# A change to a kernel

A Trainium2 kernel in raw Bass for eight cores. Each change is traced through the code before it is run; then its result is given, and at the end why.

## The inputs

From the reference program:

~~~python
kernel_name = 'mk_seq_postln_d1_jaxref_1024_abcb57'
def setup_inputs(seed: int = 0):
    np.random.seed(seed)
    _w = jnp.asarray
    def _L0_attn_setup():
        import jax, jax.numpy as jnp
        import numpy as np
        NUM_HEADS = 16
        HIDDEN = 1024
        ATTN_DIM = 64
        HEAD_OUT = 64
        OUT_DIM = 1024
        BATCH, SEQ = (2, 2048)
        def _split_heads(y, h):
            b, s, _ = y.shape
            return y.reshape(b, s, h, -1).transpose(0, 2, 1, 3)
        key = jax.random.key(seed)
        ks = jax.random.split(key, 9)
        s_in = 1.0 / np.sqrt(HIDDEN)
        s_o = 1.0 / np.sqrt(NUM_HEADS * HEAD_OUT)
        return {'x': jax.random.normal(ks[0], (BATCH, SEQ, HIDDEN), dtype=jnp.float32), 'Wq': jax.random.uniform(ks[1], (HIDDEN, NUM_HEADS * ATTN_DIM), jnp.float32, -s_in, s_in), 'bq': jax.random.uniform(ks[2], (NUM_HEADS * ATTN_DIM,), jnp.float32, -s_in, s_in), 'Wk': jax.random.uniform(ks[3], (HIDDEN, NUM_HEADS * ATTN_DIM), jnp.float32, -s_in, s_in), 'bk': jax.random.uniform(ks[4], (NUM_HEADS * ATTN_DIM,), jnp.float32, -s_in, s_in), 'Wv': jax.random.uniform(ks[5], (HIDDEN, NUM_HEADS * HEAD_OUT), jnp.float32, -s_in, s_in), 'bv': jax.random.uniform(ks[6], (HIDDEN, NUM_HEADS * HEAD_OUT)[1:], jnp.float32, -s_in, s_in), 'Wo': jax.random.uniform(ks[7], (NUM_HEADS * HEAD_OUT, OUT_DIM), jnp.float32, -s_o, s_o), 'bo': jax.random.uniform(ks[8], (OUT_DIM,), jnp.float32, -s_o, s_o)}
    _L0_attn_in = _L0_attn_setup()
    def _L0_ffn_setup():
        import jax, jax.numpy as jnp
        import numpy as np
        N_EMBD = 1024
        N_STATE = 4096
        key = jax.random.key(seed)
        k_x, k_w1, k_b1, k_w2, k_b2 = jax.random.split(key, 5)
        x = jax.random.normal(k_x, (4, 2048, N_EMBD), dtype=jnp.float32)
        w1 = jax.random.normal(k_w1, (N_EMBD, N_STATE), dtype=jnp.float32) * (1.0 / np.sqrt(N_EMBD))
        b1 = jax.random.normal(k_b1, (N_STATE,), dtype=jnp.float32) * 0.02
        w2 = jax.random.normal(k_w2, (N_STATE, N_EMBD), dtype=jnp.float32) * (1.0 / np.sqrt(N_STATE))
        b2 = jax.random.normal(k_b2, (N_EMBD,), dtype=jnp.float32) * 0.02
        return {'x': x, 'w1': w1, 'b1': b1, 'w2': w2, 'b2': b2}
    _L0_ffn_in = _L0_ffn_setup()
    _d = {
        "L0_attn_x": _L0_attn_in["x"],
        "L0_attn_Wq": _L0_attn_in["Wq"],
        "L0_attn_bq": _L0_attn_in["bq"],
        "L0_attn_Wk": _L0_attn_in["Wk"],
        "L0_attn_bk": _L0_attn_in["bk"],
        "L0_attn_Wv": _L0_attn_in["Wv"],
        "L0_attn_bv": _L0_attn_in["bv"],
        "L0_attn_Wo": _L0_attn_in["Wo"],
        "L0_attn_bo": _L0_attn_in["bo"],
        "L0_ffn_w1": _L0_ffn_in["w1"],
        "L0_ffn_b1": _L0_ffn_in["b1"],
        "L0_ffn_w2": _L0_ffn_in["w2"],
        "L0_ffn_b2": _L0_ffn_in["b2"],
    }
    _x0 = _d["L0_attn_x"]
    _d["L0_attn_x"] = jax.random.normal(jax.random.fold_in(jax.random.key(seed), 1), (8, 4096, 1024), dtype=_x0.dtype)
    del _x0
    return _d
~~~

## The kernel

This version passes the check below. Parts that the changes do not touch are left out, as marked.

~~~python
import numpy as np
from contextlib import ExitStack
import concourse.bass as bass
import concourse.mybir as mybir
from concourse.bass_utils import run_bass_kernel_spmd
F32 = mybir.dt.float32
BF16 = mybir.dt.bfloat16
AF = mybir.ActivationFunctionType
ALU = mybir.AluOpType
AXX = mybir.AxisListType.X
S = 4096
E = 1024
NP = 8
NQ = 8
NHC = 32
NDS = 16
ND = NQ * NP * NDS
NES = 8
NW = 10
NWB = 96
VW = 32 * 192
# ... lines 22 to 38 stand in the diff
def split(J):
    if J >= ND or J % NDS == 0:
        return False
    if J < 2 * KG - 2:
        return True
# ... lines 44 to 52 stand in the diff
        seq += [(1, h - LAG), (1, h - LAG + 1), (0, h), (0, h + 1)]
    return seq + [(1, h) for h in range(NHC - LAG, NHC)]
F2_SEQ = f2_order()
F2_ENDS = (F2_SEQ.index((0, NHC - 1)) + 1, 64)
def fill_bank(J, i):
    if J < 2 * KG - 2:
# ... lines 59 to 66 stand in the diff
def same_bank(J0, J1):
    return bool({fill_bank(J0, 2), fill_bank(J0, 3)} & {fill_bank(J1, 0), fill_bank(J1, 1)})
CHUNKS = ([("x", 0, i) for i in range(2)] + [("q", 0, i) for i in range(4)]
          + [("v", 0, i) for i in range(4)] + [("x", st, i) for st in (1, 2, 3) for i in range(2)]
          + [("k", 0, i) for i in range(4)] + [("x", st, i) for st in (4, 5, 6, 7) for i in range(2)])
ACT_CASTS = {-1: (0, 2), 1: (4,), 3: (6,), 5: (8,), 7: (10,), 9: (12,), 11: (14,), 13: (16,),
             15: (18,), 17: (20,), 19: (22,), 21: (24,), 23: (26,)}
DVE_CASTS = {-1: (1, 3, 5, 7), 1: (9,), 4: (11,), 7: (13,), 9: (15,), 11: (17,), 13: (19,),
             15: (21,), 17: (23,), 19: (25,), 21: (27,)}
NST = 4
def build():
    nc = bass.Bass("TRN2", target_bir_lowering=False)
    def dram_in(name, shape):
        return nc.dram_tensor(name, shape, F32, kind="ExternalInput").ap()
    x_d = dram_in("x", [S, E])
    xt_d = dram_in("xt", [NQ * 128, 8 * 512])
# ... lines 83 to 90 left out
    w1_d = dram_in("w1", [NHC * 128, 1024])
    b1_d = dram_in("b1", [128, NHC])
# ... lines 93 to 95 left out
    y_d = nc.dram_tensor("y", [S, E], F32, kind="ExternalOutput").ap()
    def scratch(name, shape):
        return nc.dram_tensor(name, shape, BF16, kind="Internal").ap()
    q_d = scratch("q_scr", [NQ * 128, S])
    k_d = scratch("k_scr", [NP * 128, S])
    v_d = scratch("v_scr", [NP * 128, VW])
    w1s_d = scratch("w1_scr", [NHC * 128, 1024])
    w2s_d = scratch("w2_scr", [2 * 16 * 128, 1024])
    with ExitStack() as st0:
        def SB(*a):
            return st0.enter_context(nc.sbuf_tensor(*a))
# ... lines 107 to 115 left out
        v_out = [sem("v_out0"), sem("v_out1")]
# ... lines 117 to 120 left out
        pe_v, dve_v = sem("pe_v"), sem("dve_v")
# ... lines 122 to 124 left out
        ld_v = [sem("ld_v0"), sem("ld_v1")]
        ld_q = [sem(f"ld_q{i}") for i in range(NP)]
# ... lines 127 to 131 left out
        pe_fill, dve_fill = sem("pe_fill"), sem("dve_fill")
        ld_h = [sem("ld_h0"), sem("ld_h1")]
        gp_bo, gp_b2 = sem("gp_bo"), sem("gp_b2")
        dve_st, dve_agg, act_ln, act_rs = sem("dve_st"), sem("dve_agg"), sem("act_ln"), sem("act_rs")
        dve_h1b, gp_h1, dve_y = sem("dve_h1b"), sem("gp_h1"), sem("dve_y")
        ld_w = [sem(f"ld_w{i}") for i in range(NW)]
        pe_w2, act_gelu = sem("pe_w2"), sem("act_gelu")
        out_y = [sem("out_y0"), sem("out_y1")]
        eps_pp = SB("eps_pp", [128, 1], F32)
        idb = SB("idb", [128, 128], BF16)
        bq_pp = SB("bq_pp", [128, 8], F32)
        bk_pp = SB("bk_pp", [128, 8], F32)
        kap_pp = SB("kap_pp", [128, 8], F32)
        b1_pp = SB("b1_pp", [128, NHC], F32)
# ... lines 146 to 152 stand in the diff
        bo_bc = SB("bo_bc", [128, E], F32)
        b2_bc = SB("b2_bc", [128, E], F32)
        q_sb = SB("q_sb", [128, NP * 512], BF16)
        with ExitStack() as stA:
            def SBA(*a):
                return stA.enter_context(nc.sbuf_tensor(*a))
            xst = [SBA(f"xst{i}", [128, 2048], F32) for i in range(NST)]
            wv_sb = SBA("wv_sb", [128, 8 * E], BF16)
            wq_sb = SBA("wq_sb", [128, 8 * E], BF16)
            vst = [SBA(f"vst{i}", [128, VW], BF16) for i in range(2)]
            qst = [SBA(f"qst{i}", [128, S], BF16) for i in range(2)]
            bv_bc = SBA("bv_bc", [128, E], F32)
            xT = SBA("xT", [128, NQ * 8 * 512], BF16)
            wk_sb = SBA("wk_sb", [128, 8 * E], BF16)
        k_sb = [SB(f"k_sb{i}", [128, S], BF16) for i in range(2)]
        w_lo = [SB(f"w_sb{i}", [128, 1024], BF16) for i in range(6)]
        raw_sb = [SB(f"raw_sb{i}", [128, 512], F32) for i in range(2)]
        dd_sb = SB("dd_sb", [128, 512], F32)
        o_sb = [SB(f"o_sb{i}", [128, S], BF16) for i in range(2)]
        wo_sb = SB("wo_sb", [128, 8 * E], BF16)
        es_sb = [SB(f"es_sb{i}", [128, 1024], BF16) for i in range(NES)]
        v_sb = [SB(f"v_sb{i}", [128, VW], BF16) for i in range(2)]
        h_sb = [[SB(f"h_sb{i}_{t}", [128, E], F32) for t in range(4)] for i in range(2)]
        h1b_sb = [SB(f"h1b_sb{i}", [128, E], BF16) for i in range(2)]
        h1T_sb = SB("h1T_sb", [128, 8 * 512], BF16)
        hT_sb = SB("hT_sb", [128, NHC * 512], BF16)
        w_sb = w_lo + [SB(f"w_sb{i}", [128, 1024], BF16) for i in range(6, NW)]
        ps_s = [PS("ps_s0", [128, 1024], F32), PS("ps_s1", [128, 1024], F32)]
        ps_od = [PS("ps_od0", [128, 512], F32), PS("ps_od1", [128, 512], F32)]
        pf = [PS("pf0", [128, 512], F32), PS("pf1", [128, 512], F32)]
        qbank = [ps_s[i // 2][:, (i % 2) * 512:(i % 2 + 1) * 512] for i in range(4)]
        vbank = [ps_od[0], ps_od[1], pf[0], pf[1]]
        def block_starts(J):
            if J >= 128 + START and (J - START) % 128 == 0:
                return J // 128 - 1
            return None
        def cast_views(i):
            kind, st, n = CHUNKS[i]
            if kind == "x":
                c0 = st * 4096 + n * 2048
                return xT[:, c0:c0 + 2048], xst[i % NST][:]
# ... lines 194 to 196 left out
        def wait_chunk(e, kind, st, n):
            i = CHUNKS.index((kind, st, n))
            e.wait_ge((act_cast, dve_cast)[i % 2], i // 2 + 1)
        def pe_stage_a(e):
            for st in range(NQ):
# ... lines 202 to 215 left out
                for half in range(2):
                    for j in range(4):
                        n = st * 8 + half * 4 + j
                        if st == 0 and j == 0:
                            wait_chunk(e, "v", 0, 2 * half)
                            wait_chunk(e, "v", 0, 2 * half + 1)
                        if n >= 4:
                            e.wait_ge(dve_v, n - 3)
                        for cc in range(8):
                            x0 = (st * 8 + cc) * 512 + j * 128
                            m = e.matmul(vbank[n % 4][:], xT[:, x0:x0 + 128],
                                         wv_sb[:, cc * E + half * 512: cc * E + (half + 1) * 512],
# ... lines 228 to 239 left out
            for st in range(NQ):
# ... lines 241 to 256 left out
        def pe_part(J, part):
            if split(J):
                return part
            return "all" if part == "lo" else None
        def pe_mm(e, out, lhsT, rhs, part, start, stop):
            r = ROWS[part]
            if part == "all":
                return e.matmul(out, lhsT, rhs, start=start, stop=stop)
            return e.matmul(out, lhsT[r, :], rhs[r, :], start=start and part == "hi",
                            stop=stop and part == "lo", tile_position=(r.start, 0))
        def pe_kproj(e, J, part, i):
            part = "all" if J < 0 else pe_part(J, part)
            if part is None:
# ... lines 270 to 273 left out
            if cc == 0 and n >= 2 and part != "lo":
                e.wait_ge(dve_fill, n - 1)
            m = pe_mm(e, pf[n % 2][:],
# ... lines 277 to 279 left out
            if cc == 7 and part != "hi":
                m.then_inc(pe_fill, 1)
        def pe_scores(e, g):
            pair, kc = g // 32, g % 32
            qc, p = pair // NP, pair % NP
            if kc == 0:
                if qc:
                    e.wait_ge(ld_k[p % 2], 16 * ((pair - NP) // 2 + 1))
                    e.wait_ge(ld_q[p], 16 * qc)
                elif p:
                    e.wait_ge(dve_fill, 8 * p)
# ... lines 291 to 294 left out
                             start=True, stop=True, tile_position=(hh * 64, 0))
                if g >= 2 and hh == 0:
                    m.wait_op(act_exp, g - 1, "sem-ge")
            m.then_inc(pe_s, 1)
        def pe_values(e, j, part, i):
            pair, dj = j // NDS, j % NDS
            b = pair % 2
            hh, g = i // 2, 2 * j + i % 2
            kc = g % 32
            if part != "hi":
# ... lines 305 to 311 stand in the diff
            r = ROWS[part]
            vals = v_sb[b][r, v0:v0 + 128]
            probs = es_sb[g % NES][r, hh * 512:(hh + 1) * 512]
            if part == "all":
                m = e.matmul(ps_od[hh][:], vals, probs, start=(kc == 0), stop=(kc == 31))
            else:
                m = e.matmul(ps_od[hh][:], vals, probs, start=(kc == 0 and part == "lo"),
                             stop=(kc == 31 and part == "hi"), tile_position=(r.start, 0))
            if part == "lo" and i % 2:
                m.then_inc(pe_lo, 1)
            elif part == "hi" and i == 1:
                m.then_inc(pe_hi, 1)
            elif part != "lo" and i == 3:
                m.then_inc(pe_pv, 1)
            elif part == "all" and i == 1 and dj == NDS - 1:
                m.then_inc(pe_o, 1)
            return m
        def pe_bank(e, n):
            e.wait_ge(dve_fill, n - 1)
        def pe_f2_waits(e, pq, q4, i):
# ... lines 332 to 344 stand in the diff
                    gi = tt * 2 + half
                    for cc in range(8):
                        u = gi * 8 + cc + 1
                        part = pe_part(128 * (pq + 1) + START + due(u), which)
                        while k < 5 * due(u):
# ... lines 350 to 356 stand in the diff
                        while k < slot(u):
                            yield
                            k += 1
                        if part is None:
                            continue
                        m = pe_mm(e, pf[gi % 2][:],
                                  o_sb[pq % 2][:, cc * 512 + tt * 128: cc * 512 + (tt + 1) * 128],
                                  wo_sb[:, cc * E + half * 512: cc * E + (half + 1) * 512],
# ... lines 365 to 370 stand in the diff
                    yield
# ... lines 372 to 378 stand in the diff
                tb = pf[gi % 2][:].bitcast(BF16)
                for cc in range(8):
                    m = e.transpose(tb[:, cc * 128:(cc + 1) * 128],
                                    h1b_sb[tt % 2][:, cc * 128:(cc + 1) * 128], idb[:])
                m.then_inc(pe_fill, 1)
            for hc in range(NHC):
                gi = G_F1 + hc
                n = NWB * pq + hc
                for cc in range(8):
                    u = U_F1 + hc * 8 + cc + 1
                    part = pe_part(128 * (pq + 1) + START + due(u), which)
                    while k < 5 * due(u):
# ... lines 391 to 400 stand in the diff
                    if part is None:
                        continue
                    m = pe_mm(e, pf[gi % 2][:], w_sb[n % NW][:, cc * 128:(cc + 1) * 128],
# ... lines 404 to 435 stand in the diff
            n = 0
            for J in range(ND + 1):
                pq = block_starts(J - 1)
                if pq is not None:
                    second.append(pe_post(e, pq, "lo"))
                for post in second:
                    next(post, None)
                if J < ND:
                    pe_scores(e, 2 * J)
                values = J >= 2 and split(J - 1)
                for i in range(4):
                    if values and i % 2 == 0:
                        m = pe_values(e, J - 2, "hi", i)
                        late = i == 2 or same_bank(J - 1, J - 1)
                        m.wait_op(pe_lo, 2 * n if late else 2 * n - 1, "sem-ge")
                    if 1 <= J <= 2 * KG - 2:
                        pe_kproj(e, J - 1, "lo", i)
                    for post in second:
                        next(post, None)
                    if values and i % 2:
                        pe_values(e, J - 2, "hi", i)
                pq = block_starts(J)
                if pq is not None:
                    first.append(pe_post(e, pq, "hi"))
                for post in first:
                    next(post, None)
                if J < ND:
                    pe_scores(e, 2 * J + 1)
                part = "lo" if split(J) else "all"
                for i in range(4):
# ... lines 466 to 472 left out
                    if J < 2 * KG - 2:
                        pe_kproj(e, J, "hi", i)
                    for post in first:
                        next(post, None)
# ... lines 477 to 479 left out
            for post in second + [pe_post(e, NQ - 1, "lo")]:
                for _ in post:
# ... lines 482 to 487 left out
        def act_stage_a(e):
            act_casts(e, -1)
            e.wait_ge(ld_c, 16 * 6)
            for st in range(NQ):
# ... lines 492 to 496 left out
                    dst = qst[st % 2] if st else q_sb
                    e.activation(dst[:, fc * 512:(fc + 1) * 512], qbank[n % 4], AF.Identity,
                                 bias=bq_pp[:, fc:fc + 1]).then_inc(act_q, 1)
                    act_casts(e, n)
        def act_exps(e, g):
            if g == 0:
                e.wait_ge(v_out[0], 64)
                e.wait_ge(v_out[1], 64)
            if g >= NES:
                e.wait_ge(pe_pv, (g - NES) // 2 + 1)
# ... lines 507 to 513 stand in the diff
                         AF.Ln, bias=eps_pp[:, 0:1]).then_inc(act_ln, 1)
            e.wait_ge(act_ln, n + 1)
# ... lines 516 to 543 stand in the diff
            for J in range(ND + 1):
                if J < ND:
                    act_exps(e, 2 * J)
                pq = block_starts(J - 1)
                if pq is not None:
                    posts.append(act_post(e, pq))
                for post in posts:
                    next(post, None)
                if J < ND:
                    act_exps(e, 2 * J + 1)
            for post in posts + [act_post(e, NQ - 1)]:
                for _ in post:
# ... lines 556 to 561 left out
        def dve_sums(e, st):
            wait_chunk(e, "x", st, 0)
            wait_chunk(e, "x", st, 1)
            e.reduce_sum(xpart[:, st * 8:(st + 1) * 8],
                         bass.AP(xT, st * 4096, [[NQ * 4096, 128], [512, 8], [1, 512]]),
                         axis=AXX).then_inc(dve_xsum, 1)
            if st == NQ - 1:
                e.wait_ge(dve_xsum, NQ)
                e.reduce_sum(xmean[:], bass.AP(xpart, 0, [[NQ * 8, 128], [1, 8], [8, NQ]]),
# ... lines 571 to 574 left out
        def dve_stage_a(e):
# ... lines 576 to 580 left out
            for st in range(NQ):
                if st >= 2:
                    e.wait_ge(v_out[st % 2], 16 * (st // 2))
                for half in range(2):
                    for j in range(4):
                        n = st * 8 + half * 4 + j
                        e.wait_ge(pe_v, n + 1)
                        e.tensor_tensor(
                            bass.AP(vst[st % 2], half * 4 * 768 + j * 192,
                                    [[VW, 128], [768, 4], [128, 2], [1, 64]]),
                            bass.AP(vbank[n % 4], 0, [[512, 128], [128, 4], [64, 2], [1, 64]]),
                            bass.AP(bv_bc, half * 512, [[E, 128], [128, 4], [64, 2], [1, 64]]),
                            ALU.add).then_inc(dve_v, 1)
# ... lines 594 to 597 left out
            e.tensor_tensor(kap_pp[:], ps_s[0][:, 0:8], bk_pp[:], ALU.add).then_inc(dve_kap, 1)
            e.wait_ge(dve_kap, 1)
            for st in range(NQ):
                e.wait_ge(pe_k0, st + 1)
                e.tensor_scalar(k_sb[0][:, st * 512:(st + 1) * 512], vbank[st % 4][:],
                                bk_pp[:, 0:1], kap_pp[:, 0:1],
                                ALU.add, ALU.subtract).then_inc(dve_k0, 1)
        def dve_kproj(e, n):
# ... lines 606 to 608 left out
            e.wait_ge(pe_fill, n + 1)
            e.tensor_scalar(k_sb[p % 2][:, st * 512:(st + 1) * 512], pf[n % 2][:],
                            bk_pp[:, p:p + 1], kap_pp[:, p:p + 1],
                            ALU.add, ALU.subtract).then_inc(dve_fill, 1)
        def dve_normalize(e, J):
            pair, dj = J // NDS - 1, J % NDS
            if pair < 0 or dj > 2:
                return
            qc, p = pair // NP, pair % NP
            if dj == 0:
                if pair:
                    e.wait_ge(dve_norm, 2 * pair)
                e.wait_ge(pe_o, pair + 1)
                e.tensor_copy(raw_sb[0][:], ps_od[0][:]).then_inc(dve_raw, 1)
                e.wait_ge(pe_pv, NDS * (pair + 1))
                e.tensor_copy(raw_sb[1][:], ps_od[1][:]).then_inc(dve_raw, 1)
                return
            if dj == 1:
                e.wait_ge(dve_raw, 2 * pair + 2)
                e.tensor_copy(dd_sb[0:64, :], raw_sb[0][64:128, :]).then_inc(dve_dd, 1)
                e.tensor_copy(dd_sb[64:128, :], raw_sb[1][0:64, :]).then_inc(dve_dd, 1)
            half = slice((dj - 1) * 256, dj * 256)
            e.wait_ge(dve_dd, 2 * pair + 2)
# ... lines 632 to 638 stand in the diff
                    e.tensor_tensor(o_sb[qc % 2][rows, p * 512:(p + 1) * 512], raw_sb[hh][rows, :],
# ... lines 640 to 695 stand in the diff
                    l += 1
                dve_transposed(e, pq, tt)
# ... lines 698 to 735 stand in the diff
            for J in range(ND + 3):
                dve_normalize(e, J)
                if J <= 2 * KG - 2 and J % 2 == 0:
                    dve_kproj(e, J // 2)
                pq = block_starts(J - 1)
                if pq is not None:
                    posts.append(dve_post(e, pq))
                for post in posts:
                    next(post, None)
            for post in posts + [dve_post(e, NQ - 1)]:
                for _ in post:
                    pass
        def sp_stage_a(e):
            for i, (kind, st, n) in enumerate(CHUNKS):
# ... lines 750 to 756 left out
                    src = bass.AP(w.tensor, n * 256, [[E, 128], [128 * E, 8], [1, 256]])
                    dst = bass.AP(xst[i % NST], 0, [[2048, 128], [256, 8], [1, 256]])
                e.dma_start(dst, src).then_inc(ld_st[i % NST], 16)
                if i == 3:
                    sp_constants(e)
        def sp_constants(e):
            for src, dst in ((bq_d, bq_pp), (bk_d, bk_pp), (b1_d, b1_pp)):
                e.dma_start(dst[:], src).then_inc(ld_c, 16)
            for src, dst in ((bv_d, bv_bc), (bo_d, bo_bc), (b2_d, b2_bc)):
# ... lines 766 to 777 stand in the diff
            qc, p = pair // NP, pair % NP
            if J % NDS == 0:
                if pair:
                    e.wait_ge(pe_pv, NDS * pair)
                if qc == 0:
                    if p:
                        e.wait_ge(dve_fill, 8 * p)
                    else:
                        e.wait_ge(dve_k0, 8)
                    e.dma_start(k_d[p * 128:(p + 1) * 128, :], k_sb[p % 2][:]).then_inc(k_out[p % 2], 16)
                if pair + 1 < NQ * NP:
                    sp_load_v(e, pair + 1)
                    p1 = (pair + 1) % NP
                    if pair + 1 >= NP:
                        e.wait_ge(k_out[p1 % 2], 16 * (p1 // 2 + 1))
                        e.dma_start(k_sb[p1 % 2][:], k_d[p1 * 128:(p1 + 1) * 128, :]).then_inc(ld_k[p1 % 2], 16)
                if 1 <= pair and (pair - 1) // NP + 1 < NQ:
                    qn, p0 = (pair - 1) // NP + 1, (pair - 1) % NP
                    e.dma_start(q_sb[:, p0 * 512:(p0 + 1) * 512],
                                q_d[qn * 128:(qn + 1) * 128, p0 * 512:(p0 + 1) * 512],
                                ).then_inc(ld_q[p0], 16)
            if J % 128 == 113:
                if qc == 0:
                    e.wait_ge(pe_fill, KG)
                if qc >= 2:
                    e.wait_ge(out_y[qc % 2], 64 * (qc // 2))
                for tt in range(4):
                    t0 = qc * 512 + tt * 128
# ... lines 806 to 818 stand in the diff
            posts = []
            for J in range(ND + 1):
                if J < ND:
                    sp_attention(e, J)
                pq = block_starts(J - 1)
                if pq is not None:
                    posts.append(sp_post(e, pq))
                for post in posts:
                    next(post, None)
            for post in posts + [sp_post(e, NQ - 1)]:
                for _ in post:
                    pass
            e.wait_ge(out_y[0], 64 * 4)
            e.wait_ge(out_y[1], 64 * 4)
        def gp_stage_a(e):
            e.dma_start(idb[:], id_d).then_inc(ld_id, 16)
            for st in range(NQ):
# ... lines 836 to 840 left out
                e.dma_start(
                    bass.AP(v_d.tensor, st * 768, [[VW, 128], [128 * VW, NP], [1, 768]]),
                    bass.AP(vst[st % 2], 0, [[VW, 128], [768, NP], [1, 768]]),
                ).then_inc(v_out[st % 2], 16)
            e.wait_ge(pe_q, 64)
            e.dma_start(bass.AP(wo_sb, 0, [[8 * E, 128], [E, 8], [1, E]]),
                        bass.AP(wo_d.tensor, 0, [[E, 128], [128 * E, 8], [1, E]]),
                        ).then_inc(ld_wo, 16)
        def gp_cast(e, i):
            src, dst, signal = (w1_d, w1s_d, cast_w1) if i < 16 else (w2_d, w2s_d, cast_w2)
            r0 = (i % 16) * 256
            e.dma_start(dst[r0:r0 + 256, :], src[r0:r0 + 256, :]).then_inc(signal, 16)
        def gp_load_w(e, n):
            if n >= NW:
# ... lines 855 to 863 stand in the diff
            if c < NHC:
                src = w1s_d[c * 128:(c + 1) * 128, :]
            else:
# ... lines 867 to 880 stand in the diff
            e.tensor_tensor(h[:], h[:], bo_bc[:], ALU.add).then_inc(gp_bo, 1)
        def gp_residual(e, pq, tt):
            h = h_sb[pq % 2][tt]
            n = 4 * pq + tt + 1
            e.wait_ge(dve_h1b, n)
            e.tensor_scalar(h[:], h[:], mv_sb[:, 2 * tt:2 * tt + 1], rs_sb[:, tt:tt + 1],
                            ALU.subtract, ALU.mult).then_inc(gp_h1, 1)
# ... lines 888 to 902 stand in the diff
            posts = []
            for J in range(ND + 1):
                if J < 96 and J % 3 == 0:
                    gp_cast(e, J // 3)
                    e.wait_ge(pe_pv, J + 1)
                if J == 120:
                    e.wait_ge(cast_w1, 16 * 16)
                    e.wait_ge(cast_w2, 16 * 16)
                if J < ND and 121 <= J % 128 <= 124:
                    gp_add_bo(e, J // 128, J % 128 - 121)
                pq = block_starts(J - 1)
                if pq is not None:
                    posts.append(gp_post(e, pq))
                for post in posts:
                    next(post, None)
            for post in posts + [gp_post(e, NQ - 1)]:
                for _ in post:
                    pass
        with nc.Block() as block:
            @block.tensor
            def _(eng):
                pe_program(eng)
            @block.scalar
            def _(eng):
                act_program(eng)
            @block.vector
            def _(eng):
                dve_program(eng)
            @block.sync
            def _(eng):
                sp_program(eng)
            @block.gpsimd
            def _(eng):
# ... lines 936 to 938 left out
def kernel(L0_attn_x, L0_attn_Wq, L0_attn_bq, L0_attn_Wk, L0_attn_bk,
# ... lines 940 to 945 left out
    xt = lambda a: f(a.reshape(NQ, 512, 8, 128).transpose(0, 3, 2, 1).reshape(NQ * 128, 4096))
    w1 = f(f(L0_ffn_w1).reshape(8, 128, NHC, 128).transpose(2, 1, 0, 3).reshape(NHC * 128, 1024))
# ... lines 948 to 959 left out
~~~

## The check

Each version is built for the chip and then run in the instruction-level simulator with its race detector on. The run must end, and the outputs must be finite and agree with the reference within bounds. A version can fail by a data race, a semaphore race, a deadlock, NaN or inf, wrong values, a read of memory that it has not written, or a refusal by the build. The simulator fills memory that was never written with NaN and refuses most reads of bytes that still belong to an earlier tile.

## Change 1, to the kernel above

~~~diff
--- before.py
+++ after.py
@@ -22,17 +22,17 @@
 LAG = 4
 EPS = 1e-5
 SCALE = 0.125
-U_T, U_F1, U_F2, U_END = 64, 80, 336, 592
-QUOTA = [4] * 16 + [0, 0] + [4] * 4 + [0] + [4] * 48 + [64, 4, 4, 36] + [4] * 53
-L_GELU = (71, 74)
+U_D, U_T, U_F1, U_F2, U_END = 64, 128, 144, 400, 592
+QUOTA = [4] * 36 + [0] + [4] * 48 + [64, 4, 4, 28] + [4] * 39
+L_GELU = (85, 88)
 START = 4
 KG = 7 * 8
 NG = 52
-G_T, G_F1, G_F2 = 8, 12, 44
+G_D, G_T, G_F1, G_F2 = 8, 10, 14, 46
 CUM = [sum(QUOTA[:i + 1]) for i in range(len(QUOTA))]
 ROWS = {"lo": slice(0, 64), "hi": slice(64, 128), "all": slice(0, 128)}
 def due(u):
-    return next(i for i, c in enumerate(CUM) if c >= u)
+    return next((i for i, c in enumerate(CUM) if c >= u), len(QUOTA))
 def slot(u):
     l = due(u)
     return 5 * l + 1 + min(u - 1 - (CUM[l - 1] if l else 0), 3)
@@ -44,9 +44,24 @@
     if J < 128 + START:
         return False
     l = (J - START) % 128
+    if J < 256 + START and U_D < CUM[l] <= U_T:
+        return False
     return QUOTA[l] == 4 and not U_T < CUM[l] <= U_F1
-def group_base(pq):
-    return KG + NG * pq
+def group(pq, gi):
+    return KG + NG * pq + gi - (2 if pq or gi >= G_D else 0)
+def f2_place(pq, q4):
+    if q4 < 3:
+        return pq, U_F2 + 64 * q4, G_F2 + 2 * q4
+    if pq < NQ - 1:
+        return pq + 1, U_D, G_D
+    return pq, U_END, NG
+def f2_group(pq, q4, ab):
+    b, _, gi = f2_place(pq, q4)
+    return group(b, gi + ab)
+def rs_index(pq, which, tp):
+    if which == 0:
+        return 4 * pq + tp - (1 if pq else 0)
+    return 4 * pq + 2 if tp == 0 else min(4 * pq + 5, 4 * NQ - 1)
 def f2_order():
     seq = [(0, h) for h in range(LAG)]
     for h in range(LAG, NHC, 2):
@@ -59,8 +74,10 @@
         return (J // 2 + 1) % 2
     l = (J - START) % 128
     u = CUM[l - 1] + i
+    if u < U_D:
+        return (u // 8) % 2
     if u < U_T:
-        return (u // 8) % 2
+        return F2_SEQ[u - U_D][0]
     if u < U_F2:
         return (G_F1 + (u - U_F1) // 8) % 2
     return F2_SEQ[(u - U_F2) % 64][0]
@@ -146,7 +163,7 @@
         xpart = SB("xpart", [128, NQ * 8], F32)
         xmean = SB("xmean", [128, 8], F32)
         xmean_b = SB("xmean_b", [128, 8], BF16)
-        st_sb = SB("st_sb", [128, 4 * 12], F32)
+        st_sb = SB("st_sb", [128, 8 * 12], F32)
         mv_sb = SB("mv_sb", [128, 8 * 2], F32)
         lnv_sb = SB("lnv_sb", [128, 8], F32)
         rs_sb = SB("rs_sb", [128, 8], F32)
@@ -305,7 +322,7 @@
                 if j == ND - 1 and i == 0:
                     e.wait_ge(act_exp, 2 * ND)
                 if dj == 0 and i == 0:
-                    e.wait_ge(ld_v[b], 16 * (pair // 2 + 1))
+                    e.wait_ge(ld_v[b], 16 * (pair // 2 + 1 + (b == 0)))
                 if dj == 0 and pair and i % 2 == 0:
                     e.wait_ge(dve_raw, 2 * (pair - 1) + hh + 1)
             v0 = kc * 192 + hh * 64
@@ -332,13 +349,39 @@
             for ab, hc in F2_SEQ[i:i + 4]:
                 n = NWB * pq + NHC + q4 * 16 + hc // 2
                 if hc == 0:
-                    pe_bank(e, group_base(pq) + G_F2 + 2 * q4 + ab)
+                    pe_bank(e, f2_group(pq, q4, ab))
                 if ab == 0 and hc % 2 == 0:
                     e.wait_ge(ld_w[n % NW], 16 * (n // NW + 1))
                 if q4 == 0 and ab == 0 and hc in (0, 24):
                     e.wait_ge(act_gelu, 2 * pq + 1 + hc // 24)
+        def pe_f2(e, pq, q4, which, k):
+            b, u0, g0 = f2_place(pq, q4)
+            tp = q4 // 2
+            for i, (ab, hc) in enumerate(F2_SEQ):
+                u = u0 + i + 1
+                part = pe_part(128 * (b + 1) + START + due(u), which)
+                while k < 5 * due(u):
+                    yield
+                    k += 1
+                if part in ("hi", "all") and i % 4 == 0:
+                    pe_f2_waits(e, pq, q4, i)
+                while k < slot(u):
+                    yield
+                    k += 1
+                if part is None:
+                    continue
+                n = NWB * pq + NHC + q4 * 16 + hc // 2
+                t0 = hc * 512 + (2 * tp + ab) * 128
+                m = pe_mm(e, pf[ab][:], hT_sb[:, t0:t0 + 128],
+                          w_sb[n % NW][:, (hc % 2) * 512:(hc % 2 + 1) * 512],
+                          part, hc == 0, hc == NHC - 1)
+                if part != "hi":
+                    if hc == NHC - 1:
+                        m.then_inc(pe_fill, 1)
+                    elif ab == 1 and hc % 2 == 1:
+                        m.then_inc(pe_w2, 1)
+            return k
         def pe_post(e, pq, which):
-            base = group_base(pq)
             k = 0
             for tt in range(4):
                 for half in range(2):
@@ -350,7 +393,7 @@
                             yield
                             k += 1
                         if part in ("hi", "all") and cc == 0:
-                            pe_bank(e, base + gi)
+                            pe_bank(e, group(pq, gi))
                             if gi == 0:
                                 e.wait_ge(ld_wo, 16)
                                 e.wait_ge(dve_norm, 2 * NP * (pq + 1))
@@ -365,6 +408,8 @@
                                   part, cc == 0, cc == 7)
                         if part != "hi" and cc == 7:
                             m.then_inc(pe_fill, 1)
+            if pq:
+                k = yield from pe_f2(e, pq - 1, 3, which, k)
             for tt in range(4):
                 gi = G_T + tt
                 while k < slot(U_T + 4 * tt + 4):
@@ -372,7 +417,7 @@
                     k += 1
                 if which == "hi":
                     continue
-                pe_bank(e, base + gi)
+                pe_bank(e, group(pq, gi))
                 e.wait_ge(dve_h1b, 4 * pq + tt + 1)
                 if pq == 0 and tt == 0:
                     e.wait_ge(ld_id, 16)
@@ -391,10 +436,10 @@
                         yield
                         k += 1
                     if part in ("hi", "all") and cc == 0:
-                        pe_bank(e, base + gi)
+                        pe_bank(e, group(pq, gi))
                         e.wait_ge(ld_w[n % NW], 16 * (n // NW + 1))
                         if hc == 0:
-                            e.wait_ge(dve_fill, base + G_F1)
+                            e.wait_ge(dve_fill, group(pq, G_F1))
                     while k < slot(u):
                         yield
                         k += 1
@@ -404,32 +449,10 @@
                               h1T_sb[:, cc * 512:(cc + 1) * 512], part, cc == 0, cc == 7)
                     if part != "hi" and cc == 7:
                         m.then_inc(pe_fill, 1)
-            for q4 in range(4):
-                tp = q4 // 2
-                for i, (ab, hc) in enumerate(F2_SEQ):
-                    u = U_F2 + 64 * q4 + i + 1
-                    part = pe_part(128 * (pq + 1) + START + due(u), which)
-                    while k < 5 * due(u):
-                        yield
-                        k += 1
-                    if part in ("hi", "all") and i % 4 == 0:
-                        pe_f2_waits(e, pq, q4, i)
-                    while k < slot(u):
-                        yield
-                        k += 1
-                    if part is None:
-                        continue
-                    gi = G_F2 + 2 * q4 + ab
-                    n = NWB * pq + NHC + q4 * 16 + hc // 2
-                    t0 = hc * 512 + (2 * tp + ab) * 128
-                    m = pe_mm(e, pf[gi % 2][:], hT_sb[:, t0:t0 + 128],
-                              w_sb[n % NW][:, (hc % 2) * 512:(hc % 2 + 1) * 512],
-                              part, hc == 0, hc == NHC - 1)
-                    if part != "hi":
-                        if hc == NHC - 1:
-                            m.then_inc(pe_fill, 1)
-                        elif ab == 1 and hc % 2 == 1:
-                            m.then_inc(pe_w2, 1)
+            for q4 in range(3):
+                k = yield from pe_f2(e, pq, q4, which, k)
+            if pq == NQ - 1:
+                yield from pe_f2(e, pq, 3, which, k)
         def pe_program(e):
             pe_stage_a(e)
             first, second = [], []
@@ -507,7 +530,7 @@
             e.activation(es_sb[g % NES][:], ps_s[g % 2][:], AF.Exp, scale=SCALE,
                          ).wait_op(pe_s, g + 1, "sem-ge").then_inc(act_exp, 1)
         def act_rstd(e, pq, which, tp):
-            n = 4 * pq + 2 * which + tp
+            n = rs_index(pq, which, tp)
             c = which * 4 + tp * 2
             e.wait_ge(dve_agg, 2 * (n + 1))
             e.activation(lnv_sb[:, c:c + 2], bass.AP(mv_sb, 2 * c + 1, [[16, 128], [2, 2]]),
@@ -516,28 +539,33 @@
             e.activation(rs_sb[:, c:c + 2], lnv_sb[:, c:c + 2], AF.Exp,
                          scale=-0.5).then_inc(act_rs, 1)
         def act_post(e, pq):
-            base = group_base(pq)
             l = 0
             for tp in range(2):
-                while l < due(32 * (tp + 1)) + 2:
+                while l < due(32 * (tp + 1)) + 4:
                     yield
                     l += 1
                 act_rstd(e, pq, 0, tp)
+            if pq:
+                while l < due(U_T) + 4:
+                    yield
+                    l += 1
+                act_rstd(e, pq - 1, 1, 1)
             while l < L_GELU[0]:
                 yield
                 l += 1
-            e.wait_ge(dve_fill, base + G_F1 + 24)
+            e.wait_ge(dve_fill, group(pq, G_F1 + 24))
             e.activation(hT_sb[:, 0:24 * 512], hT_sb[:, 0:24 * 512], AF.Gelu).then_inc(act_gelu, 1)
             while l < L_GELU[1]:
                 yield
                 l += 1
-            e.wait_ge(dve_fill, base + G_F1 + 32)
+            e.wait_ge(dve_fill, group(pq, G_F1 + 32))
             e.activation(hT_sb[:, 24 * 512:], hT_sb[:, 24 * 512:], AF.Gelu).then_inc(act_gelu, 1)
-            for tp in range(2):
-                while l < due(U_F2 + 128 * (tp + 1)) + 2:
-                    yield
-                    l += 1
-                act_rstd(e, pq, 1, tp)
+            while l < due(U_F2 + 128) + 2:
+                yield
+                l += 1
+            act_rstd(e, pq, 1, 0)
+            if pq == NQ - 1:
+                act_rstd(e, pq, 1, 1)
         def act_program(e):
             act_stage_a(e)
             posts = []
@@ -632,7 +660,7 @@
             e.reciprocal(dd_sb[:, half], dd_sb[:, half]).then_inc(dve_rc, 1)
             if dj == 2:
                 if qc >= 2 and p == 0:
-                    e.wait_ge(pe_fill, group_base(qc - 2) + G_T)
+                    e.wait_ge(pe_fill, group(qc - 2, 7) + 1)
                 e.wait_ge(dve_rc, 2 * (pair + 1))
                 for hh in range(2):
                     rows = slice(64 * hh, 64 * hh + 64)
@@ -640,56 +668,75 @@
                                     dd_sb[rows, :], ALU.mult).then_inc(dve_norm, 1)
         def dve_stats(e, pq, which, tt, half):
             h = h_sb[pq % 2][tt]
-            n = 16 * pq + 8 * which + 2 * tt + half
-            c = which * 4 + tt
-            e.bn_stats(st_sb[:, tt * 12 + half * 6: tt * 12 + half * 6 + 6],
-                       h[:, half * 512:(half + 1) * 512]).then_inc(dve_st, 1)
-            return n, c
+            c0 = (which * 4 + tt) * 12 + half * 6
+            e.bn_stats(st_sb[:, c0:c0 + 6], h[:, half * 512:(half + 1) * 512]).then_inc(dve_st, 1)
         def dve_mean_var(e, pq, which, tt):
             c = which * 4 + tt
-            e.bn_aggr(mv_sb[:, 2 * c:2 * c + 2], st_sb[:, tt * 12:(tt + 1) * 12]).then_inc(dve_agg, 1)
+            e.bn_aggr(mv_sb[:, 2 * c:2 * c + 2], st_sb[:, c * 12:(c + 1) * 12]).then_inc(dve_agg, 1)
         def dve_apply(e, pq, which, tt):
             c = which * 4 + tt
             h = h_sb[pq % 2][tt]
-            e.wait_ge(act_rs, 4 * pq + 2 * which + tt // 2 + 1)
+            e.wait_ge(act_rs, rs_index(pq, which, tt // 2) + 1)
             if which == 0 and tt >= 2:
-                e.wait_ge(pe_fill, group_base(pq) + G_T + tt - 1)
+                e.wait_ge(pe_fill, group(pq, G_T + tt - 2) + 1)
             dst, signal = (h, dve_y) if which else (h1b_sb[tt % 2], dve_h1b)
             e.tensor_scalar(dst[:], h[:], mv_sb[:, 2 * c:2 * c + 1], rs_sb[:, c:c + 1],
                             ALU.subtract, ALU.mult).then_inc(signal, 1)
         def dve_transposed(e, pq, tt):
             gi = G_T + tt
-            n = group_base(pq) + gi
-            e.wait_ge(pe_fill, n + 1)
+            e.wait_ge(pe_fill, group(pq, gi) + 1)
             e.tensor_copy(bass.AP(h1T_sb, tt * 128, [[4096, 128], [512, 8], [1, 128]]),
                           pf[gi % 2][:].bitcast(BF16).rearrange("p (c t) -> p c t", c=8),
                           ).then_inc(dve_fill, 1)
+        def dve_f2(e, pq, q4, nst, l):
+            b, u0, g0 = f2_place(pq, q4)
+            half = q4 % 2
+            cols = slice(half * 512, (half + 1) * 512)
+            for ab in range(2):
+                tt = 2 * (q4 // 2) + ab
+                h = h_sb[pq % 2][tt]
+                n = group(b, g0 + ab)
+                while l < due(u0 + F2_ENDS[ab]):
+                    yield
+                    l += 1
+                e.wait_ge(pe_fill, n + 1)
+                e.wait_ge(gp_b2, 4 * pq + tt + 1)
+                e.tensor_tensor(h[:, cols], pf[ab][:], h[:, cols], ALU.add).then_inc(dve_fill, 1)
+                e.wait_ge(dve_fill, n + 1)
+                dve_stats(e, pq, 1, tt, half)
+                nst += 1
+                if half:
+                    e.wait_ge(dve_st, nst)
+                    dve_mean_var(e, pq, 1, tt)
+            return nst, l
         def dve_post(e, pq):
-            base = group_base(pq)
             h = h_sb[pq % 2]
             l = 0
-            nst = 16 * pq
+            nst = 16 * pq - (2 if pq else 0)
             for tt in range(4):
                 for half in range(2):
                     gi = 2 * tt + half
+                    n = group(pq, gi)
                     cols = slice(half * 512, (half + 1) * 512)
                     while l < due(8 * gi + 8):
                         yield
                         l += 1
-                    e.wait_ge(pe_fill, base + gi + 1)
+                    e.wait_ge(pe_fill, n + 1)
                     e.wait_ge(gp_bo, 4 * pq + tt + 1)
                     e.tensor_tensor(h[tt][:, cols], pf[gi % 2][:], h[tt][:, cols],
                                     ALU.add).then_inc(dve_fill, 1)
-                    e.wait_ge(dve_fill, base + gi + 1)
+                    e.wait_ge(dve_fill, n + 1)
                     dve_stats(e, pq, 0, tt, half)
                 nst += 2
                 e.wait_ge(dve_st, nst)
                 dve_mean_var(e, pq, 0, tt)
-                if tt == 2:
-                    dve_apply(e, pq, 0, 0)
+            for tt in range(2):
+                while l < due(U_D) + 2 + tt:
                     yield
                     l += 1
-                    dve_apply(e, pq, 0, 1)
+                dve_apply(e, pq, 0, tt)
+            if pq:
+                nst, l = yield from dve_f2(e, pq - 1, 3, nst, l)
             for tt in range(4):
                 while l < due(U_T + 4 * tt + 4):
                     yield
@@ -698,38 +745,27 @@
                 if tt < 2:
                     dve_apply(e, pq, 0, tt + 2)
             for hc in range(NHC):
-                gi = G_F1 + hc
+                n = group(pq, G_F1 + hc)
                 while l < due(U_F1 + 8 * hc + 8):
                     yield
                     l += 1
-                e.wait_ge(pe_fill, base + gi + 1)
-                e.tensor_scalar(hT_sb[:, hc * 512:(hc + 1) * 512], pf[gi % 2][:],
+                e.wait_ge(pe_fill, n + 1)
+                e.tensor_scalar(hT_sb[:, hc * 512:(hc + 1) * 512], pf[hc % 2][:],
                                 b1_pp[:, hc:hc + 1], None, ALU.add).then_inc(dve_fill, 1)
-            for q4 in range(4):
-                tp, half = q4 // 2, q4 % 2
-                cols = slice(half * 512, (half + 1) * 512)
-                for ab in range(2):
-                    tt = 2 * tp + ab
-                    gi = G_F2 + 2 * q4 + ab
-                    while l < due(U_F2 + 64 * q4 + F2_ENDS[ab]):
-                        yield
-                        l += 1
-                    e.wait_ge(pe_fill, base + gi + 1)
-                    e.wait_ge(gp_b2, 4 * pq + tt + 1)
-                    e.tensor_tensor(h[tt][:, cols], pf[gi % 2][:], h[tt][:, cols],
-                                    ALU.add).then_inc(dve_fill, 1)
-                    e.wait_ge(dve_fill, base + gi + 1)
-                    dve_stats(e, pq, 1, tt, half)
-                    nst += 1
-                    if half:
-                        e.wait_ge(dve_st, nst)
-                        dve_mean_var(e, pq, 1, tt)
-                if half:
-                    for ab in range(2):
-                        while l < due(U_F2 + 64 * q4 + 64) + 3 + ab:
-                            yield
-                            l += 1
-                        dve_apply(e, pq, 1, 2 * tp + ab)
+                if pq and hc in (1, 2):
+                    dve_apply(e, pq - 1, 1, hc + 1)
+            nst, l = yield from dve_f2(e, pq, 0, nst, l)
+            nst, l = yield from dve_f2(e, pq, 1, nst, l)
+            for tt in range(2):
+                while l < due(U_F2 + 128) + 3 + tt:
+                    yield
+                    l += 1
+                dve_apply(e, pq, 1, tt)
+            nst, l = yield from dve_f2(e, pq, 2, nst, l)
+            if pq == NQ - 1:
+                yield from dve_f2(e, pq, 3, nst, l)
+                for tt in (2, 3):
+                    dve_apply(e, pq, 1, tt)
         def dve_program(e):
             dve_stage_a(e)
             posts = []
@@ -766,12 +802,16 @@
                 e.dma_start(dst[:], bass.AP(src.tensor, 0, [[0, 128], [1, E]])).then_inc(ld_c, 16)
         def sp_load_v(e, pair):
             b = pair % 2
+            p = pair % NP
             if pair == 0:
-                e.wait_ge(v_out[0], 64)
-                e.wait_ge(v_out[1], 64)
                 e.wait_ge(q_out[0], 16 * 3)
                 e.wait_ge(q_out[1], 16 * 4)
-            p = pair % NP
+                e.wait_ge(v_out[0], 64)
+                e.wait_ge(v_out[1], 48)
+                e.dma_start(v_sb[0][:, :7 * 768], v_d[0:128, :7 * 768]).then_inc(ld_v[0], 16)
+                e.wait_ge(v_out[1], 64)
+                e.dma_start(v_sb[0][:, 7 * 768:], v_d[0:128, 7 * 768:]).then_inc(ld_v[0], 16)
+                return
             e.dma_start(v_sb[b][:], v_d[p * 128:(p + 1) * 128, :]).then_inc(ld_v[b], 16)
         def sp_attention(e, J):
             pair = J // NDS
@@ -806,13 +846,18 @@
                     e.dma_start(h_sb[qc % 2][tt][:], x_d[t0:t0 + 128, :]).then_inc(ld_h[qc % 2], 16)
         def sp_post(e, pq):
             l = 0
-            for tt in range(4):
-                while l < due(U_F2 + 128 * (tt // 2 + 1)) + 4 + tt % 2:
+            places = [(pq, 0, due(U_F2 + 128) + 4), (pq, 1, due(U_F2 + 128) + 5)]
+            if pq:
+                places = [(pq - 1, 2, due(U_F1 + 16) + 4), (pq - 1, 3, due(U_F1 + 24) + 4)] + places
+            if pq == NQ - 1:
+                places += [(pq, 2, 128), (pq, 3, 128)]
+            for b, tt, place in places:
+                while l < place:
                     yield
                     l += 1
-                e.wait_ge(dve_y, 4 * pq + tt + 1)
-                t0 = pq * 512 + tt * 128
-                e.dma_start(y_d[t0:t0 + 128, :], h_sb[pq % 2][tt][:]).then_inc(out_y[pq % 2], 16)
+                e.wait_ge(dve_y, 4 * b + tt + 1)
+                t0 = b * 512 + tt * 128
+                e.dma_start(y_d[t0:t0 + 128, :], h_sb[b % 2][tt][:]).then_inc(out_y[b % 2], 16)
         def sp_program(e):
             sp_stage_a(e)
             sp_load_v(e, 0)
@@ -855,9 +900,9 @@
                 pq, c = (n - NW) // NWB, (n - NW) % NWB
                 q4, i = (c - NHC) // 16, (c - NHC) % 16
                 if c < NHC:
-                    e.wait_ge(pe_fill, group_base(pq) + G_F1 + c + 1)
+                    e.wait_ge(pe_fill, group(pq, G_F1 + c) + 1)
                 elif i == 15:
-                    e.wait_ge(pe_fill, group_base(pq) + G_F2 + 2 * q4 + 2)
+                    e.wait_ge(pe_fill, f2_group(pq, q4, 1) + 1)
                 else:
                     e.wait_ge(pe_w2, 15 * (4 * pq + q4) + i + 1)
             c = n % NWB
@@ -867,14 +912,14 @@
                 row = (((c - NHC) // 16) % 2) * 16 + (c - NHC) % 16
                 src = w2s_d[row * 128:(row + 1) * 128, :]
             e.dma_start(w_sb[n % NW][:], src).then_inc(ld_w[n % NW], 16)
-        def load_due(c):
-            if c < NW:
+        def load_due(n):
+            if n < NW:
                 return 0
-            c -= NW
+            pq, c = (n - NW) // NWB, (n - NW) % NWB
             if c < NHC:
                 return due(U_F1 + 8 * c + 8)
             q4, i = (c - NHC) // 16, (c - NHC) % 16
-            return due(U_F2 + 64 * q4 + F2_SEQ.index((1, 2 * i + 1)) + 1)
+            return due(f2_place(pq, q4)[1] + F2_SEQ.index((1, 2 * i + 1)) + 1)
         def gp_add_bo(e, pq, tt):
             e.wait_ge(ld_h[pq % 2], 64 * (pq // 2 + 1))
             h = h_sb[pq % 2][tt]
@@ -888,15 +933,19 @@
             e.wait_ge(gp_h1, n)
             e.tensor_tensor(h[:], h[:], b2_bc[:], ALU.add).then_inc(gp_b2, 1)
         def gp_post(e, pq):
-            loads = 0
+            n = NWB * pq - 16 + NW if pq else 0
+            end = NWB * (pq + 1) - (0 if pq == NQ - 1 else 16 - NW)
             for l in range(len(QUOTA)):
-                while loads < NWB and load_due(loads) <= l:
-                    gp_load_w(e, NWB * pq + loads)
-                    loads += 1
+                while n < end and load_due(n) <= l:
+                    gp_load_w(e, n)
+                    n += 1
                 for tt in range(4):
-                    if l == (21, 24, 33, 36)[tt]:
+                    if l == (19, 22, 36, 39)[tt]:
                         gp_residual(e, pq, tt)
                 yield
+            while n < end:
+                gp_load_w(e, n)
+                n += 1
         def gp_program(e):
             gp_stage_a(e)
             e.wait_ge(ld_c, 16 * 6)
~~~

### Trace

1. Hunks in order.
- Constants: `U_D`, `U_T`, `QUOTA`, `G_D`; the last quarter of F2 moves into the next block's l=16..31.
- `split`, `group`, `f2_place`, `f2_group`, `rs_index`, `fill_bank`: numbering of pf banks, `pe_fill`/`dve_fill`, `act_rs`.
- `st_sb` grows from 48 to 96 floats per partition (192 B).
- `pe_values`: `ld_v[0]` gains 16.
- `pe_f2`/`pe_post`: pf banks, hT_sb, w_sb, `pe_w2`.
- ACT: order of `act_rstd`, gelu places.
- DVE: `dve_f2`, stats, applies, `dve_y`.
- SP: `sp_load_v` pair 0 becomes two DMAs with a weaker first wait; `sp_post` places.
- GP: weight-load ranges, `load_due`, residual places.

2. Does QUOTA cover the units? 36·4=144 (l=0..35), 0 at l=36, 48·4 gives 336 at l=84, 64 gives 400 at l=85, then 4+4+28=436 at l=88, 39·4=156 gives 592 at l=127. Length 128, total `U_END`. `fill_bank` at l=0 reads `CUM[-1]`=592, (592-400)%64=0, so F2_SEQ[0..3], bank 0, which matches output-projection group 0.

3. Are group numbers dense? pq=0: gi 0..7 give KG+0..7, gi 10..51 give KG+8..49. pq=1, gi 0 gives KG+50. pq=7, q4=3 uses gi 52,53 directly after gi 51. The subtraction is even, and G_D=8, G_T=10, G_F1=14, G_F2=46 are even, so `pf[ab]` and `pf[hc % 2]` agree with group parity. `pe_bank` asks `dve_fill >= n-1`, which is evacuation of group n-2, the same bank. PE and DVE both go through projection, previous F2 quarter, transposes, F1, F2 quarters 0..2. These counts agree.

4. Statistics. bn_stats increments: pq=0 gives 8+6=14, and `16 * pq - 2` starts pq=1 at 14; pq=1 adds 8+2+6, giving 30. `rs_index`: pq=0 gives 0, 1, 2; pq=1 gives 3, 4, then 5 for the previous tp=1, then 6; pq=7 ends at 30 and min(33,31)=31. dve_agg totals before each are 2,4,6,8,10,12,14, equal to `2 * (n + 1)`. Half-0 stats of tiles 2 and 3 survive the next block's first statistics because c0 now contains `which * 4`. dve_y runs tt 0,1 in the own block, then 2,3 at hc 1,2 of the next, matching `4 * b + tt + 1`.

5. Could the reorder deadlock? DVE applies tt 0,1 at l=17,18; ACT makes that rstd at l=11 from aggregates due at l=7. The late rstd at l=35 needs DVE's l=31. Transposes at l=32 need dve_h1b already issued. Gelu at l=85 needs F1 group 23, due at l=84. DVE's normalize stall falls at l≡12 mod 16, and no F2 quarter opens a bank there (l=16, 96, 112). No cycle found.

6. Weight loads. Block 1 starts at n=90, whose predecessor 80 is q4=3, i=0, placed by `f2_place(0,3)` at U_D of block 1. Block 0 ends at n=89, which waits for n=79, q4=2, i=15. Last block: n=752+ has due 128 and falls to the final `while n < end`. hT_sb is rewritten by DVE only after F1 groups that PE issues behind the moved quarter. h_sb reload at J%128=113 waits `out_y` of qc-2, whose last stores go out at l=46 of the preceding post. These close.

7. `sp_load_v(e, 0)`. Data first: `e.wait_ge(v_out[0], 64)` covers st 0,2,4,6 and `e.wait_ge(v_out[1], 48)` covers st 1,3,5, so columns 0..7·768 of v_d are named correctly. Could 48 be met early by st=7? DVE waits `v_out[1]` 48 before refilling vst[1] for st=7, and the store follows that refill if the unprinted wait is on dve_v, so the count looks sound. ld_v[0]: pair 0 waits 32, pair 2 waits 48; consistent with two DMAs.

8. But whose bytes does v_sb[0] occupy? stA closes before k_sb is allocated, so the later tensors reuse its space. In KiB from stA's base: xst 0–32, wv 32–48, wq 48–64, vst[0] 64–76, vst[1] 76–88, qst 88–104, bv_bc 104–108. Later: k_sb 0–16, w_lo 16–28, raw 28–32, dd 32–34, o_sb 34–50, wo 50–66, es 66–82, v_sb[0] 82–94. So v_sb[0] starts inside vst[1], at its byte 6144, and continues into qst[0]. The printed waits fit this layout: `act_exps` waits both v_out at 64 before writing es_sb, and pair 0 waits q_out though it reads no q data. wo also touches vst[0] by 2 KiB; whether its load is ordered there depends on lines of gp_stage_a left out.

9. Who uses vst[1] after v_out[1]=48? DVE's st=7 trip passes `e.wait_ge(v_out[st % 2], 16 * (st // 2))` at exactly 48 and writes vst[1]; with half=1 the offset is 4·768 elements = 6144 bytes, the first byte of v_sb[0]. The Pool DMA then reads all of vst[1] for st=7. The new first DMA writes 7·768·2=10752 bytes, KiB 82–92.5, covering vst[1]'s entire upper half.

10. Does another wait order them? v_out[0]=64 speaks for st=6 only. q_out[1]=64 speaks for the q store of st=7; its completion does not tell that the separate v store has read vst[1]. The Trainium skill's DMA page states that DMAs are not ordered by sharing an engine or queue, and that the completion semaphore is the order available. The full `v_out[1]` 64 wait now stands after the first DMA, so it guards only the second one. PE's value matmuls wait far later and do not help. The SP write is unordered with the st=7 store's read, and with DVE's writes too. Corrupted v for st=7 could follow, but the unordered access comes first.

11. Weighing: the block rescheduling traces clean. The weakened wait in `sp_load_v` lets the early load overwrite the live upper half of vst[1] on every layout in which stA's space is reused in order. The forecast is a data race between the first v_sb[0] load and the last vst[1] accesses; wrong values would be secondary. The residual doubt is the exact allocator placement and the omitted Pool lines.

Verdict before the run: it fails with a data race (chance of passing: 14 in 100).

### Result

The version failed with a data race.

~~~text
RaceCondition: Single-core race (core 0)
WRITE(vst1) without proper synchronization with prior op WRITE(v_sb0) that updates ld_v0 to 16, but this WRITE only waited on ld_v0 >= 0. The prior op is SDMA packets on HWDGE queue of SP (qSPDynamicHW) engines 0,1,2,3,4,5,6,7,8,9,10,11,12,13,14,15 (#34 on engine 0).
Prior Instruction I-30757 :  SP DMACopy out=[dt.bfloat16@v_sb0_set:[[6144, 128], [1, 5376]]] in=[dt.bfloat16@v_scr_set:[[6144, 128], [1, 5376]]] queue=qSPDynamicHW mode=Copy oob_is_err=True cce_op=AluOpType.bypass single_packet=False ant_dge_precooked=True  update:S[ld_v0]+=16
Current Instruction I-28096 : DVE TensorTensor out=[dt.bfloat16@vst1_set+3072:[[6144, 128], [768, 4], [128, 2], [1, 64]]] in=[dt.float32@ps_od0_set:[[512, 128], [1, 512]], dt.float32@bv_bc_set+512:[[1024, 128], [1, 512]]] op=AluOpType.add  update:S[dve_v]++1
~~~

## Trying a fix

Steps 8 to 10 found it: I-30757 is the early load of 5376 columns, I-28096 the half=1 DVE write at vst1+3072, which waits on no ld_v0. Only columns from 4·768, over qst[0], may load before v_out[1]=64; the lower ones must wait.

~~~diff
--- before.py
+++ after.py
@@ -323,5 +323,5 @@
                     e.wait_ge(act_exp, 2 * ND)
                 if dj == 0 and i == 0:
-                    e.wait_ge(ld_v[b], 16 * (pair // 2 + 1 + (b == 0)))
+                    e.wait_ge(ld_v[b], 16 * (pair // 2 + 1 + 2 * (b == 0)))
                 if dj == 0 and pair and i % 2 == 0:
                     e.wait_ge(dve_raw, 2 * (pair - 1) + hh + 1)
@@ -809,6 +809,7 @@
                 e.wait_ge(v_out[0], 64)
                 e.wait_ge(v_out[1], 48)
-                e.dma_start(v_sb[0][:, :7 * 768], v_d[0:128, :7 * 768]).then_inc(ld_v[0], 16)
+                e.dma_start(v_sb[0][:, 4 * 768:7 * 768], v_d[0:128, 4 * 768:7 * 768]).then_inc(ld_v[0], 16)
                 e.wait_ge(v_out[1], 64)
+                e.dma_start(v_sb[0][:, :4 * 768], v_d[0:128, :4 * 768]).then_inc(ld_v[0], 16)
                 e.dma_start(v_sb[0][:, 7 * 768:], v_d[0:128, 7 * 768:]).then_inc(ld_v[0], 16)
                 return
~~~

The early load now covers KiB 88 to 92.5, inside qst[0], whose stores the q_out waits cover; the part over vst[1] follows its last store. Pair 0 counts 48 on ld_v[0], pair 2 counts 64. The risks are allocator placement, the st=7 increment after the wait for 48, likely ordered by an unprinted dve_v wait, and a fault in the rescheduled blocks that the early stop hid. The trace of those blocks held, so passing is likelier than not. Chance of passing: 77 in 100.

The patched version passed the check.

The run confirms that the split load of pair 0 and its counts of 48 and 64 on `ld_v[0]` pass with the rescheduled blocks; the patched version was not run on a chip. The patch cures the fault and gives up only the early load of columns 0 to 4·768, the part over `vst[1]`. That "the q_out waits cover" the `qst[0]` stores rests on left-out lines of `gp_stage_a`.

## Why change 1 failed

A load must wait for the last write of its source's bytes and also for other engines' last earlier use, read or write, of its destination's. The printed scopes give the second duty: `stA` closes before `v_sb` is allocated. Before the change, `e.wait_ge(v_out[1], 64)` stood ahead of the only load of pair 0 and did both for the stores from `vst[1]`.

A chip would be exposed too: engines run independently and only semaphores order them, by the Trainium skill's overview page.

The trace in hindsight. The forecast of the trace was right. Steps 8 to 10 decided it. The reported pair settles step 11's doubt about allocator placement, as far as the overlap goes, and is the one in step 10's clause "with DVE's writes too". The race with the store's read, put first in step 10, was not reported.

Step 6 is false in "n=752+ has due 128": `load_due` subtracts `NW` first, so 752 leads to quarter 2, i=6, and the first load with due 128 is n=762. The conclusion there stands. Step 5's list of openings leaves out F2 quarter 0, which opens at l=86; that is not 12 mod 16 either, so its conclusion stands too.

Steps 7, 8 and 10 leaned on left-out lines for the Pool waits, the order of the `wo` load and the q store. The patched version keeps the rescheduling of steps 2 to 6 and passes with it.

To carry over. When a change splits a load and lowers its wait to what the source data needs, check also who last used the destination's bytes: here they had belonged to a tensor of a closed scope, and the larger count had been guarding that reuse.
